# A change to a kernel

A Trainium2 kernel in raw Bass. Each change is traced through the code before it is run; then its result is given, and at the end why.

## The inputs

From the reference program:

~~~python
kernel_name = 'mk_flamingo_gated_d1_seqx_r2_9a1a53'
~~~

The reference program's inputs, by name, type and shape:

~~~text
x: float32 [8, 512, 512]
ctx_1024: float32 [8, 512, 512]
g_xattn: float32 [1]
g_ffn: float32 [1]
L0_xattn_w_sim: float32 [1536]
L0_xattn_b_sim: float32 [1]
L0_xattn_W_qv: float32 [2048, 512]
L0_xattn_b_qv: float32 [512]
L0_ffn_Wq: float32 [512, 512]
L0_ffn_Wk: float32 [512, 512]
L0_ffn_Ws: float32 [512, 40]
L0_ffn_Wd: float32 [512, 40]
L0_ffn_Wv: float32 [5, 512, 64]
L0_ffn_Wo: float32 [5, 64, 512]
~~~

## The kernel

This version passes the check below. Parts that the changes do not touch are left out, as marked.

~~~python
from contextlib import ExitStack
from dataclasses import dataclass
import concourse.bass as bass
from concourse import mybir
F32 = mybir.dt.float32
F32R = mybir.dt.float32r
I32 = mybir.dt.int32
BF16 = mybir.dt.bfloat16
ALU = mybir.AluOpType
ACT = mybir.ActivationFunctionType
AX_X = mybir.AxisListType.X
P = 128
# ... lines 13 to 15 left out
    both, diff, var, guess = work[:, 0:2], work[:, 2], work[:, 3], work[:, 4]
# ... lines 17 to 77 left out
def cross_attention(nc, block, both, x, ctx, ctx_t, g_xattn, w_sim, w_sim_cols, b_sim, w_qv, b_qv, x1, w_vsd, wq, wk):
    B, T, D = x.shape
    NT, ND = T // P, D // P
    assert NT == ND == 4
    with ExitStack() as mem:
        def sb(name, shape, dt=F32):
            return mem.enter_context(nc.sbuf_tensor(name, shape, dt))
        def sem(name):
            return mem.enter_context(nc.semaphore(name))
# ... lines 87 to 125 left out
        ps_s = mem.enter_context(nc.psum_tensor("ps_s", [P, 2, T], F32))
# ... lines 127 to 364 left out
        turned_e = [ps_t[:]] + [bank.rearrange("p (k t) -> p k t", k=ND) for bank in (ps_s[:, 0, :], ps_s[:, 1, :], ps_b[:])]
# ... lines 366 to 368 left out
        turned_y = [ps_h[:, 0, :], ps_s[:, 0, :], ps_s[:, 1, :], ps_t[:].rearrange("p k t -> p (k t)")]
        @block.scalar
        def _(act):
# ... lines 372 to 405 left out
            def softmax_exp(b, t):
# ... lines 407 to 409 left out
                act.activation(a_sb[:, t % 2, :], ps_s[:, t % 2, :], ACT.Exp, bias=nmax[:, t:t + 1],
# ... lines 411 to 531 left out
        def _(dve):
# ... lines 533 to 618 left out
            def row_max(b, t):
                dve.wait_ge(s_ready, b * NT + t + 1)
                dve.tensor_reduce(nmax[:, t:t + 1], ps_s[:, t % 2, :], AX_X, ALU.max, negate=True).then_inc(
# ... lines 622 to 807 left out
        def _(pe):
# ... lines 809 to 836 left out
            def scores(b, t, first=False):
# ... lines 838 to 850 left out
                product(ps_s[:, t % 2, :], lambda l, k: es_t2[:, l, k, t * P:(t + 1) * P],
# ... lines 852 to 912 left out
                for part in range(2):
                    feats(b, 2, part)
                    if not more:
                        turn_y(2 * part)
                        turn_y(2 * part + 1)
            def softmax(b, first):
                scores(b, 0, first)
                if not first:
                    scores(b, 1, False)
                    feats(b - 1, *LAST_FEATS[0])
                    scores(b, 2, False)
                    turn_a(b, 0, False)
                    turn_a(b, 1, False)
                    scores(b, 3, False)
                    feats(b - 1, *LAST_FEATS[1])
                    feats(b - 1, *LAST_FEATS[2])
                    turn_a(b, 2, False)
                    turn_a(b, 3, False)
                    turn_totals(b)
                    feats(b - 1, *LAST_FEATS[3])
                    return
                scores(b, 1, True)
                first_dots(0)
                fill(4)
                scores(b, 2, True)
                turn_a(b, 0, True)
                scores(b, 3, True)
                turn_a(b, 1, True)
                turn_a(b, 2, True)
                first_dots(1)
                fill(4)
                first_dots(2)
                fill(3)
                turn_a(b, 3, True)
                fill(4)
                first_dots(NT - 1)
            pe.wait_ge(stats_done, 1)
            fill(18)
            turn_e(0, 0, True)
            turn_e(0, 1, True)
            fill(8)
            softmax(0, True)
            first_feats(0, True, True)
            softmax(1, False)
            with pe.Fori(1, B - 1) as b:
                first_feats(b, True)
                softmax(b + 1, False)
            first_feats(B - 1, False)
            for t, part in LAST_FEATS:
                feats(B - 1, t, part)
def expert_attention(nc, block, both, x1, g_ffn, wk, wo, out):
    B, T, D = x1.shape
    NT, ND = T // P, D // P
    H, DH = 8, 64
    NV = wo.shape[0]
    E = NV // DH
    NL = H * E
    NX = NV + 2 * NL
    PAIRS = H // 2
    KZ = -(-NV // P)
    SCALE = float(DH) ** -0.5
    assert NT == ND == 4 and 2 * DH == P and H * DH == D
    LAST = KZ - 1
    HALF = NV - LAST * P
    assert 2 * HALF == P
    STEPS = H * NT
    BANKS = 4
    PAIR = 2 * NT
    ROUNDS = STEPS // BANKS
    SCORES, BEFORE, TURNS, BEHIND, AFTER = range(5)
    PLACES = range(5)
    def head_tile(n):
        return n // PAIR * 2 + n % 2, n % PAIR // 2
    AT = {}
    for t in range(NT):
        AT["turn_y", t] = ((-3, BEHIND), (-3, BEHIND), (-2, BEFORE), (-2, BEFORE))[t]
    for t in range(NT):
        AT["experts", t] = ((-2, BEFORE), (-2, BEHIND), (-2, BEHIND), (0, BEFORE))[t]
        AT["result", t] = ((12, BEFORE), (12, BEFORE), (12, BEHIND), (12, BEHIND))[t]
    for p in range(PAIRS):
# ... lines 993 to 1004 stand in the diff
    CUT = 5
    assert ROUNDS - CUT == 3
    HALVES = [(half, slice(half * NT // 2, half * NT // 2 + NT // 2)) for half in range(2)]
    assert all(CUT - ROUNDS <= n < CUT + ROUNDS for n, place in AT.values())
    FIRST_AT = {**AT, ("experts", 2): (-1, BEHIND), ("q", 2): (1, BEHIND), ("k", 2): (2, BEFORE),
                ("values", 0): (4, BEFORE)}
    def units_at(n, *places, table=AT):
        return [what for what, at in table.items() if at[0] == n and at[1] in places]
    RING = 3
    ORDER = [what for n in range(CUT, CUT + ROUNDS) for place in PLACES
             for what in units_at(n, place) + units_at(n - ROUNDS, place) if what[0] != "values"]
    AHEAD = [what for what in ORDER if AT[what][0] < CUT]
    assert len(ORDER) % RING == 0
    FIRST_IN = {("q", 0): ("experts", 2), ("k", 0): ("experts", 0), ("experts", 2): ("experts", 1)}
    FIRST_BEHIND = {("q", 0): None, ("k", 0): ("experts", 0), ("experts", 2): ("experts", 1), ("experts", 3): ("k", 0),
                    ("q", 1): ("experts", 2), ("q", 2): ("q", 0)}
    def bank_of(what, first=False):
        return ORDER.index(FIRST_IN.get(what, what) if first else what) % RING
    with ExitStack() as mem:
        def sb(name, shape, dt=F32):
            return mem.enter_context(nc.sbuf_tensor(name, shape, dt))
        def sem(name):
            return mem.enter_context(nc.semaphore(name + "_2"))
        ident, x1_norm, x1_stats, stage, spare = both.ident, both.x1_norm, both.x1_stats, both.stage, both.spare
        wk2 = sb("wk2", [P, 2, ND, D], F32R)
        wq2 = both.c_t2
        wx2 = both.c_2[:, :, :, 0:NX]
        wo2 = sb("wo2", [P, 2, KZ, D], F32R)
        y_t2 = both.es_t2
        q2 = sb("q2", [P, 2, 2, T], F32R)
        k2 = sb("k2", [P, 2, 2, T], F32R)
        pt = sb("pt", [P, 4, NT, T])
        z_t2 = sb("z_t2", [P, 2, KZ, T], F32R)
        z_all = sb("z", [P, NT, KZ * P])
        z = z_all[:, :, 0:NV]
        xv = sb("xv", [P, NT, E, DH])
        logits = sb("logits", [P, 2, E, NT * H])
        beaten = sb("beaten", [P, 2, E, E, NT * H], BF16)
        halves = sb("halves", [P, 2 * E, 2, NT * H], BF16)
        pick = sb("pick", [P, 2, E, NT, H])
        sig = sb("sig", [P, E, NT * H])
        coef = sb("coef", [P, H, NT, E])
        v_acc = spare[:, 0].rearrange("p q (t a k) -> p q t a k", t=NT, a=2)
        probs = both.tmp
        x_res, (o_t, v_tmp) = both.x_sb, (spare[:, 1, i, :] for i in range(2))
        v_tmp = v_tmp.rearrange("p (t a k) -> p t a k", t=NT, a=2)
        z_tmp = sb("z_tmp", [P, 2, NT, E, DH])
        gate = sb("gate_2", [P, 1])
        gate_raw = sb("gate_raw_2", [P, 1])
        norm = sb("norm", [P, 2, NT])
        last_mean = sb("last_mean", [P, NT])
        last_work = sb("last_work", [P, 5, NT])
        nmax = sb("nmax_2", [P, STEPS])
        den = sb("den_2", [P, H, NT])
        rden = sb("rden_2", [P, H, NT])
        ps_s = mem.enter_context(nc.psum_tensor("ps_s_2", [P, BANKS, T], F32))
        ps_o = mem.enter_context(nc.psum_tensor("ps_o_2", [P, T], F32))
        ps_r = mem.enter_context(nc.psum_tensor("ps_r_2", [P, RING, D], F32))
        gate_loaded = sem("gate_loaded")
        cleared = sem("cleared")
        gate_ready = sem("gate_ready")
        x1_loaded = sem("x1_loaded")
        xres_loaded = sem("xres_loaded")
        out_stored = sem("out_stored")
        wo_loaded = [sem(f"wo_loaded{k}") for k in range(KZ)]
        w_hi = {name: sem(name + "_hi") for name in ("wk", "wo")}
        w_lo = {"wx": both.wx_lo, "wq": both.wq_lo, **{name: sem(name + "_lo") for name in ("wk", "wo")}}
        y_act, yt_ps, yt_hi, yt_lo = both.y_act, both.yt_ps, both.yt_hi, both.yt_lo
        norm_ready = sem("norm_ready")
        last_newton = sem("last_newton")
        ex_ps = sem("ex_ps")
        xv_ready = sem("xv_ready")
        logits_ready = sem("logits_ready")
        compared = sem("compared")
        gates = sem("gates")
        sig_exp = sem("sig_exp")
        pick_ready = sem("pick_ready")
        mask_ready = sem("mask_ready")
        q_ps = sem("q_ps")
        q_hi = sem("q_hi")
        q_lo = sem("q_lo")
        k_ps = sem("k_ps")
        k_hi = sem("k_hi")
        k_lo = sem("k_lo")
        v_steps = sem("v_steps")
        s_ready = sem("s_ready")
        nmax_ready = sem("nmax_ready")
        p_exp = sem("p_exp")
        pt_ps = sem("pt_ps")
        pt_ready = sem("pt_ready")
        o_ps = sem("o_ps")
        o_ready = sem("o_ready")
        to_ps = sem("to_ps")
        rden_ready = sem("rden_ready")
        coef_ready = sem("coef_ready")
        z_dve = sem("z_dve")
        z_pool = sem("z_pool")
        z_copied = sem("z_copied")
        z_ready = sem("z_ready")
        z_last = sem("z_last")
        zt_ps = sem("zt_ps")
        zt_hi = sem("zt_hi")
        zt_lo = sem("zt_lo")
        res_ps = sem("res_ps")
        out_ready = sem("out_ready")
        z_more = [place.rearrange("p k t -> p (k t)")[:, 0:NT * NV].rearrange("p (t e k) -> p t e k", t=NT, e=E)
                  for place in (stage[:], pt[:, 0], pt[:, 1])]
        z_by_expert = z.rearrange("p t (e k) -> p t e k", e=E)
        def last_product(h):
            return z_more[h - 4] if 4 <= h < H - 1 else z_tmp[:, h % 2]
# ... lines 1115 to 1121 stand in the diff
        x1_dram = x1.rearrange("b (t p) d -> b p t d", p=P)
        out_dram = out.rearrange("b (t p) d -> b p t d", p=P)
        weights = {"wk": wk2, "wo": wo2}
        WEIGHT_TILES = [(name, k) for name in ("wk", "wo") for k in range(KZ if name == "wo" else ND)]
        def of(dram, b):
            return dram[bass.ds(b, 1)].rearrange("o p t d -> (o p) t d")
        def own_rows(name, half, k):
            return slice(0, HALF if (name, half, k) == ("wo", 1, LAST) else P)
        def weight_tile(name, half, k):
            return weights[name][own_rows(name, half, k), half, k, :]
        wo_raw = z_tmp[:].rearrange("p a t e k -> p (a t e k)")[:, 0:KZ * D].rearrange("p (k n) -> p k n", k=KZ)
        raw = {"wk": probs, "wo": wo_raw}
        def passing(name, half, k):
            return raw[name][own_rows(name, half, k), k, :]
        WO_HI_AT = CUT - ROUNDS + 1
        WO_LO_AT = WO_HI_AT + 1
        def first_end(eng):
            eng.wait_ge(both.feat_ps, B * NT)
            eng.wait_ge(both.x1_ready, B * NT)
        def take_weight_lo(eng, name, k):
            eng.wait_ge(w_hi[name], k + 1)
            eng.tensor_tensor(weight_tile(name, 1, k), passing(name, 1, k),
                              weights[name][own_rows(name, 1, k), 0, k, :].bitcast(F32),
                              ALU.subtract).then_inc(w_lo[name], 1)
        def head_rows(a):
            return slice(a * DH, a * DH + DH)
        COMPARISONS, GATES = 2 * (E - 1), 5
        V_STEPS = 2 * E - 1
        POOL_SUMS, LAST_PAIR = H - 3, PAIRS - 1
        @block.sync
        def _(sp):
            def load_x1(b):
                sp.dma_start(stage[:], of(x1_dram, b)).then_inc(x1_loaded, 16)
            def load_residual(b):
                sp.dma_start(x_res[:], of(x1_dram, b)).then_inc(xres_loaded, 16)
            def store(b):
                for t in range(NT):
                    sp.wait_ge(out_ready, NT + b * NT + t + 1)
                    sp.dma_start(of(out_dram, b)[:, t, :], x_res[:, t, :]).then_inc(out_stored, 16)
            def steady(b, more):
                if more:
                    sp.wait_ge(yt_ps, b * NT + 2 * NT)
                    load_x1(b + 2)
                store(b)
                sp.wait_ge(out_stored, (b + 1) * NT * 16)
                load_residual(b + 1)
            first_end(sp)
            for k in range(LAST):
                sp.dma_start(passing("wo", 0, k), wo[k * P:(k + 1) * P, :]).then_inc(wo_loaded[k], 16)
            for place in (0, HALF):
                sp.dma_start(wo_raw[place:place + HALF, LAST, :], wo[LAST * P:NV, :]).then_inc(wo_loaded[LAST], 16)
            sp.dma_start(gate_raw[:], g_ffn.partition_broadcast(P)).then_inc(gate_loaded, 16)
            sp.wait_ge(both.x1_stored, B * NT * 16)
            sp.wait_ge(both.x1_stats_done, B * NT)
            load_residual(0)
            sp.wait_ge(yt_ps, NT)
            load_x1(1)
            with sp.Fori(0, B - 2) as b:
                steady(b, True)
            steady(B - 2, False)
            for t in range(NT - 1):
                sp.wait_ge(out_ready, NT + (B - 1) * NT + t + 1)
                sp.dma_start(of(out_dram, B - 1)[:, t, :], x_res[:, t, :]).then_inc(out_stored, 16)
            for half, cols in enumerate(LAST_COLS):
                sp.wait_ge(out_ready, NT + B * NT + half)
                sp.dma_start(of(out_dram, B - 1)[:, NT - 1, cols], x_res[:, NT - 1, cols]).then_inc(out_stored, 16)
            sp.wait_ge(out_stored, (B * NT + 1) * 16)
        @block.gpsimd
        def _(pool):
            for k in range(ND):
                take_weight_lo(pool, "wk", k)
            first_end(pool)
            pool.memset(beaten[:], 0.0).then_inc(cleared, 1)
            pool.wait_ge(cleared, 1)
            pool.memset(wo2[HALF:P, 1, LAST, :].bitcast(F32), 0.0).then_inc(cleared, 1)
            def mix_values(b, p, first=False):
                count = (b * PAIRS + p) * V_STEPS
                if p == 0:
                    pool.wait_ge(pick_ready, b + 1)
                    pool.wait_ge(xv_ready, b * NT + NT)
                    if first:
                        pool.wait_ge(w_lo["wx"], ND)
                if not first:
                    pool.wait_ge(o_ps, b * PAIRS - PAIRS + p + 1)
# ... lines 1206 to 1223 left out
            def rest(b, first=False):
                for p in range(1, PAIRS):
                    mix_values(b, p, first)
                for p in range(LAST_PAIR - 1):
# ... lines 1228 to 1237 left out
            with pool.Fori(0, B - 2) as b:
                mix_sums(b, LAST_PAIR - 1)
                mix_values(b + 1, 0)
                rest(b + 1)
            mix_sums(B - 2, LAST_PAIR - 1)
            for p in range(PAIRS):
# ... lines 1244 to 1246 left out
            pool.wait_ge(coef_ready, B * PAIRS)
# ... lines 1248 to 1250 left out
        def _(act):
# ... lines 1252 to 1264 left out
            def scores_exp(b, n, first):
# ... lines 1266 to 1269 left out
                act.activation(probs[:, n % BANKS, :], ps_s[:, n % BANKS, :], ACT.Exp, bias=nmax[:, n:n + 1],
                               accum_out=den[:, h, t:t + 1]).then_inc(p_exp, 1)
            def probs_copy(b, n, first):
                h, t = head_tile(n)
                act.wait_ge(pt_ps, b * STEPS + n + 1)
                if t == 0 and (h >= 4 or not first):
                    act.wait_ge(o_ps, b * PAIRS + h // 2 - 1)
                act.activation(pt[:, h % 4, :, t * P:(t + 1) * P],
                               ps_s[:, n % BANKS, :].rearrange("p (k t) -> p k t", k=NT), ACT.Copy).then_inc(pt_ready, 1)
            def out_copy(b, p, first):
                act.wait_ge(o_ps, b * PAIRS + p + 1)
                if p or not first:
                    act.wait_ge(to_ps, b * PAIRS + p)
                act.activation(o_t[:], ps_o[:], ACT.Copy).then_inc(o_ready, 1)
            def part_hi(b, name, n, first):
                ps = ps_r[:, bank_of((name, n), first), :]
                if name == "turn_y":
                    act.wait_ge(yt_ps, b * NT + n + 1)
                    if n == 0 and not first:
                        act.wait_ge(k_ps, b * PAIRS)
                    act.activation(y_t2[:, 0, :, n * P:(n + 1) * P], ps.rearrange("p (k t) -> p k t", k=ND),
                                   ACT.Copy).then_inc(yt_hi, 1)
                elif name == "experts":
                    act.wait_ge(ex_ps, b * NT + n + 1)
                    if n == 0 and not first:
                        act.wait_ge(v_steps, b * PAIRS * V_STEPS)
# ... lines 1296 to 1301 left out
                elif name == "q":
                    act.wait_ge(q_ps, b * PAIRS + n + 1)
                    act.activation(q2[:, n % 2, 0, :], ps, ACT.Copy, scale=SCALE).then_inc(q_hi, 1)
                elif name == "k":
                    act.wait_ge(k_ps, b * PAIRS + n + 1)
# ... lines 1307 to 1313 left out
            def step(b, n, place, first=False):
                if place == SCORES:
                    if n in OUT_AT and not first:
                        out_copy(b, OUT_AT.index(n), first)
# ... lines 1318 to 1322 left out
                    if n in OUT_AT and first:
                        out_copy(b, OUT_AT.index(n), first)
                elif place == BEFORE:
                    units_hi(b, units_at(n, BEFORE, table=FIRST_AT if first else AT), first)
# ... lines 1327 to 1335 left out
                elif place == BEHIND:
                    if n == NORMALISE_AT and not first:
                        normalise(b, (2, 3))
                    units_hi(b, units_at(n, BEHIND, AFTER, table=FIRST_AT if first else AT), first)
# ... lines 1340 to 1343 left out
            def out_copy_half(half):
                act.wait_ge(o_ps, B * PAIRS + half)
                if half == 0:
                    act.wait_ge(to_ps, B * PAIRS - 1)
                cols = half_cols(half)
                act.activation(o_t[:, cols], (ps_s[:, 0] if half else ps_o)[:, half_cols(0)], ACT.Copy).then_inc(o_ready, 1)
# ... lines 1350 to 1352 left out
            def turned_z_hi(half, k):
                act.wait_ge(zt_ps, (B - 1 + half) * KZ + k + 1)
                act.activation(z_t2[:, int(k == LAST), k, half_cols(half)], ps_s[:, 1 + k, half_cols(0)],
# ... lines 1356 to 1396 left out
        def _(dve):
# ... lines 1398 to 1409 left out
            def row_max(b, n):
                dve.wait_ge(s_ready, b * STEPS + n + 1)
                dve.tensor_reduce(nmax[:, n:n + 1], ps_s[:, n % BANKS, :], AX_X, ALU.max, negate=True).then_inc(nmax_ready, 1)
            def mix_product(b, h):
                p, a = h // 2, h % 2
                if a == 0:
                    dve.wait_ge(to_ps, b * PAIRS + p + 1)
                    dve.wait_ge(coef_ready, b * PAIRS + p + 1)
                if 3 <= h < 2 * LAST_PAIR + 2:
                    dve.wait_ge(z_pool, b * POOL_SUMS + min(h - 2, POOL_SUMS))
                ps = ps_r[:, bank_of(("turn_o", p)), :].rearrange("p (t a k) -> p t a k", t=NT, a=2)
                out = z_tmp[:, h % 2] if h else z.rearrange("p t (e k) -> p t e k", e=E)
                shape = [P, NT, E, DH]
                dve.tensor_tensor(out, ps[:, :, a, :].unsqueeze(2).broadcast_to(shape),
                                  coef[:, h].unsqueeze(3).broadcast_to(shape), ALU.mult).then_inc(z_dve, 1)
            def mix_sum(b, h):
                dve.wait_ge(z_dve, b * H + h + 1)
                if h == 2 * LAST_PAIR:
# ... lines 1428 to 1435 left out
                dve.reciprocal(rden[:, heads, :], den[:, heads, :]).then_inc(rden_ready, 1)
            def coefficients(b, p):
                heads = slice(2 * p, 2 * p + 2)
                dve.wait_ge(rden_ready, b * PAIRS + p + 1)
                if p == 0:
                    dve.wait_ge(mask_ready, b + 1)
                dve.tensor_tensor(coef[:, heads], pick[:, 1, :, :, heads].rearrange("p e t h -> p h t e"),
                                  rden[:, heads, :].unsqueeze(3).broadcast_to([P, 2, NT, E]),
                                  ALU.mult).then_inc(coef_ready, 1)
            def part_lo(b, name, n, first):
                ps = ps_r[:, bank_of((name, n), first), :]
                if name == "turn_y":
                    cols = slice(n * P, (n + 1) * P)
                    dve.wait_ge(yt_hi, b * NT + n + 1)
                    dve.tensor_tensor(y_t2[:, 1, :, cols], ps.rearrange("p (k t) -> p k t", k=ND),
                                      y_t2[:, 0, :, cols].bitcast(F32), ALU.subtract).then_inc(yt_lo, 1)
                elif name == "q":
                    dve.wait_ge(q_hi, b * PAIRS + n + 1)
                    dve.scalar_tensor_tensor(q2[:, n % 2, 1, :], ps, SCALE, q2[:, n % 2, 0, :].bitcast(F32), ALU.mult,
                                             ALU.subtract).then_inc(q_lo, 1)
                elif name == "k":
                    dve.wait_ge(k_hi, b * PAIRS + n + 1)
                    dve.tensor_tensor(k2[:, n % 2, 1, :], ps, k2[:, n % 2, 0, :].bitcast(F32),
                                      ALU.subtract).then_inc(k_lo, 1)
                elif name == "turn_z":
                    dve.wait_ge(zt_hi, b * KZ + n + 1)
                    rows, high = (slice(HALF, P), 1) if n == LAST else (slice(0, P), 0)
                    dve.tensor_tensor(z_t2[rows, 1, n, :], ps[rows], z_t2[rows, high, n, :].bitcast(F32),
                                      ALU.subtract).then_inc(zt_lo, 1)
                elif name == "result":
                    if n == 0:
                        dve.wait_ge(xres_loaded, b * 16 + 16)
                        dve.wait_ge(gate_ready, 1)
                    dve.wait_ge(res_ps, b * NT + n + 1)
                    dve.scalar_tensor_tensor(x_res[:, n, :], ps, gate[:, 0:1], x_res[:, n, :],
                                             ALU.mult, ALU.add).then_inc(out_ready, 1)
            def compare(b):
                dve.wait_ge(logits_ready, b * NT + NT)
                square = beaten[:].rearrange("p s k j g -> p s (k j) g")
                for d in range(1, E):
                    early, late = logits[:, :, 0:E - d, :], logits[:, :, d:E, :]
                    for first_place, other, than, order in ((d, late, early, ALU.is_gt), (d * E, early, late, ALU.is_ge)):
                        places = square[:, :, bass.ds(first_place, E - d, step=E + 1), :]
                        dve.tensor_tensor(places, other, than, order).then_inc(compared, 1)
            def count_better(b):
                dve.wait_ge(compared, (b + 1) * COMPARISONS)
                rows = beaten[:].rearrange("p s k j g -> p (s k) j g")
                dve.tensor_tensor(halves[:], rows[:, :, 0:2, :], rows[:, :, 2:4, :], ALU.add).then_inc(gates, 1)
                dve.wait_ge(gates, b * GATES + 1)
                dve.tensor_tensor(halves[:, :, 0, :], halves[:, :, 0, :], halves[:, :, 1, :], ALU.add).then_inc(gates, 1)
                dve.wait_ge(sig_exp, b + 1)
                dve.wait_ge(gates, b * GATES + 2)
                dve.tensor_tensor(logits[:].rearrange("p s k g -> p (s k) g"), halves[:, :, 0, :], rows[:, :, 4, :],
                                  ALU.add).then_inc(gates, 1)
            def count_values(b):
                dve.tensor_scalar(sig[:], sig[:], 1.0, None, ALU.add).then_inc(gates, 1)
            def invert(b):
                dve.wait_ge(gates, b * GATES + 4)
                dve.reciprocal(sig[:], sig[:]).then_inc(gates, 1)
            def route_values(b, first):
                dve.wait_ge(gates, b * GATES + GATES)
                if not first:
                    dve.wait_ge(v_steps, b * PAIRS * V_STEPS)
                dve.scalar_tensor_tensor(pick[:, 0].rearrange("p e t h -> p e (t h)"), logits[:, 0], 1.5, sig[:],
                                         ALU.is_lt, ALU.mult).then_inc(pick_ready, 1)
                if not first:
                    dve.wait_ge(coef_ready, b * PAIRS)
                dve.tensor_scalar(pick[:, 1].rearrange("p e t h -> p e (t h)"), logits[:, 1], 1.5, None,
                                  ALU.is_lt).then_inc(mask_ready, 1)
            def step(b, n, place, first=False):
                if place == SCORES:
                    if n == NORMALISE_AT and not first:
                        take_norm(b)
                    for p in range(PAIRS):
                        if n == 2 * p + 2:
                            row_sums(b, p)
                    if 0 <= n < ROUNDS:
                        for tile in range(n * BANKS, n * BANKS + BANKS):
                            row_max(b, tile)
                    if n == 1:
# ... lines 1516 to 1524 stand in the diff
                    if n in COEFFICIENTS_AT:
                        coefficients(b, COEFFICIENTS_AT.index(n))
                elif place == TURNS:
                    if n == LAST_SUMS_AT[0]:
                        mix_sum(b, H - 2)
                    if n == 0:
                        if first:
                            dve.wait_ge(cleared, 2)
                        compare(b)
# ... lines 1534 to 1540 stand in the diff
                        part_lo(b, name, i, first)
            def last_mix(h, pair_turned):
                p, a = h // 2, h % 2
                if a == 0:
                    dve.wait_ge(to_ps, (B - 1) * PAIRS + p + 1)
                    dve.wait_ge(coef_ready, (B - 1) * PAIRS + p + 1)
                if h == 3:
                    dve.wait_ge(z_last, 1)
                shape = [P, NT, E, DH]
                dve.tensor_tensor(last_product(h), pair_turned[:, :, a, :].unsqueeze(2).broadcast_to(shape),
                                  coef[:, h].unsqueeze(3).broadcast_to(shape), ALU.mult).then_inc(z_dve, 1)
            def last_mix_half(half, tiles, a):
                h = H - 2 + a
                if a == 0:
                    dve.wait_ge(to_ps, B * PAIRS + half)
                    dve.wait_ge(coef_ready, B * PAIRS)
                elif half == 0:
                    dve.wait_ge(z_pool, (B - 1) * POOL_SUMS + 1)
                bank = ps_o if half else ps_r[:, bank_of(("turn_o", LAST_PAIR))]
                turned = bank[:, half_cols(0)].rearrange("p (t a k) -> p t a k", t=NT // 2, a=2)
                shape = [P, NT // 2, E, DH]
                dve.tensor_tensor(last_product(h)[:, tiles], turned[:, :, a, :].unsqueeze(2).broadcast_to(shape),
                                  coef[:, h, tiles].unsqueeze(3).broadcast_to(shape), ALU.mult).then_inc(z_dve, 1)
            def last_add(h, tiles, products, sums):
                dve.wait_ge(z_dve, (B - 1) * H + products)
                if sums:
                    dve.wait_ge(z_last, sums)
                dve.tensor_tensor(z_by_expert[:, tiles], z_by_expert[:, tiles], last_product(h)[:, tiles],
                                  ALU.add).then_inc(z_last, 1)
            def turned_z_lo(half, k):
                dve.wait_ge(zt_hi, (B - 1 + half) * KZ + k + 1)
                rows, high = (slice(HALF, P), 1) if k == LAST else (slice(0, P), 0)
                cols = half_cols(half)
                dve.tensor_tensor(z_t2[rows, 1, k, cols], ps_s[rows, 1 + k, half_cols(0)],
                                  z_t2[rows, high, k, cols].bitcast(F32), ALU.subtract).then_inc(zt_lo, 1)
            def last_result(b, t):
                if t == 0:
                    dve.wait_ge(xres_loaded, b * 16 + 16)
                dve.wait_ge(res_ps, b * NT + t + 1)
                dve.scalar_tensor_tensor(x_res[:, t, :], last_bank(t), gate[:, 0:1], x_res[:, t, :], ALU.mult,
                                         ALU.add).then_inc(out_ready, 1)
            def last_rounds(b):
                tiles = range((CUT + 1) * BANKS, STEPS)
                (first, first_tiles), (second, second_tiles) = HALVES
                everything = slice(0, NT)
                last_add(1, everything, 2, 0)
                row_sums(b, 2)
                for n in tiles[:BANKS]:
                    row_max(b, n)
                coefficients(b, 2)
                for h in (2, 3):
                    last_mix(h, turned_pair(1))
                last_add(2, everything, 3, 1)
                for n in tiles[BANKS:]:
                    row_max(b, n)
                last_mix(4, turned_pair(2))
                row_sums(b, 3)
                coefficients(b, 3)
                last_mix(5, turned_pair(2))
                for a in range(2):
                    last_mix_half(first, first_tiles, a)
                dve.wait_ge(z_pool, b * POOL_SUMS + 2)
                last_add(5, first_tiles, 6, 2)
                last_add(6, first_tiles, 7, 3)
                last_add(7, first_tiles, 8, 4)
                last_mix_half(second, second_tiles, 0)
                for k in range(KZ):
                    turned_z_lo(first, k)
                last_mix_half(second, second_tiles, 1)
                dve.wait_ge(z_pool, b * POOL_SUMS + 3)
                last_add(6, second_tiles, 9, 5)
                last_add(7, second_tiles, 10, 6)
                last_result(b, 0)
                for k in range(KZ):
                    turned_z_lo(second, k)
                for t in range(1, NT - 1):
                    last_result(b, t)
                for half, cols in enumerate(LAST_COLS):
                    dve.wait_ge(res_ps, B * NT + half)
                    dve.scalar_tensor_tensor(x_res[:, NT - 1, cols], ps_s[:, half, cols], gate[:, 0:1],
# ... lines 1621 to 1641 left out
        def _(pe):
            pe.wait_ge(yt_lo, NT)
            pe.wait_ge(both.hc_ready, B)
            def wait_read(b, what):
# ... lines 1646 to 1651 left out
                elif name == "q":
                    pe.wait_ge(q_lo, b * PAIRS + n + 1)
                elif name == "k":
                    pe.wait_ge(k_lo, b * PAIRS + n + 1)
                elif name == "turn_o":
# ... lines 1657 to 1661 left out
            def wait_bank(b, what, first, last):
# ... lines 1663 to 1666 left out
                place = ORDER.index(what) - RING
                while True:
# ... lines 1669 to 1673 left out
                    place -= RING
                    if first and place < 0:
                        return
            def shared(b, name, n, first, last):
# ... lines 1678 to 1682 left out
                ps = ps_r[:, bank_of((name, n), first), :]
                wait_bank(b, (name, n), first, last)
                if name == "turn_y":
                    pe.wait_ge(y_act, b * NT + n + 1)
                    for k in range(ND):
                        end = pe.transpose(ps[:, k * P:(k + 1) * P], stage[:, n, k * P:(k + 1) * P], ident[:])
                    end.then_inc(yt_ps, 1)
                elif name in "qk":
# ... lines 1691 to 1695 left out
                    for m, (k, l, r) in enumerate(every):
                        end = pe.matmul(ps, w2[:, l, k, n * P:(n + 1) * P], y_t2[:, r, k, :], start=m == 0,
                                        stop=m == len(every) - 1)
                    end.then_inc(q_ps if name == "q" else k_ps, 1)
                elif name == "experts":
# ... lines 1701 to 1704 left out
                    for m, (k, l, r) in enumerate(every):
                        end = pe.matmul(ps[:, 0:NX], y_t2[:, l, k, n * P:(n + 1) * P], wx2[:, r, k, :], start=m == 0,
                                        stop=m == len(every) - 1)
                    end.then_inc(ex_ps, 1)
                elif name == "turn_o":
                    pe.wait_ge(o_ready, b * PAIRS + n + 1)
                    for t in range(NT):
                        end = pe.transpose(ps[:, t * P:(t + 1) * P], o_t[:, t * P:(t + 1) * P], ident[:])
                    end.then_inc(to_ps, 1)
                elif name == "turn_z":
# ... lines 1715 to 1718 left out
                    for t in range(NT):
                        end = pe.transpose(ps[:, t * P:(t + 1) * P], z_all[:, t, n * P:(n + 1) * P], ident[:])
                    end.then_inc(zt_ps, 1)
                else:
# ... lines 1723 to 1726 left out
                    for m, (k, l, r) in enumerate(every):
                        if n == 0 and m % len(PASSES) == 0:
                            pe.wait_ge(zt_lo, b * KZ + k + 1)
                        end = pe.matmul(ps, z_t2[:, l, k, n * P:(n + 1) * P], wo2[:, r, k, :],
                                        start=m == 0, stop=m == len(every) - 1)
                    end.then_inc(res_ps, 1)
            def scores(b, n, first):
                p, t = n // PAIR, n % PAIR // 2
                if n % PAIR == 0:
                    pe.wait_ge(q_lo, b * PAIRS + p + 1)
                    pe.wait_ge(k_lo, b * PAIRS + p + 1)
                if n >= BANKS or not first:
                    pe.wait_ge(pt_ready, b * STEPS + n + 2 - BANKS)
                for m, (l, r) in enumerate(PASSES):
                    for a in range(2):
                        end = pe.matmul(ps_s[:, (n + a) % BANKS, :], q2[head_rows(a), p % 2, l, t * P:(t + 1) * P],
                                        k2[head_rows(a), p % 2, r, :], start=m == 0, stop=m == len(PASSES) - 1)
                        if m == len(PASSES) - 1:
                            end.then_inc(s_ready, 1)
            def turn_probs(b, n):
                pe.wait_ge(p_exp, b * STEPS + n + 1)
                for k in range(NT):
                    end = pe.transpose(ps_s[:, n % BANKS, k * P:(k + 1) * P], probs[:, n % BANKS, k * P:(k + 1) * P],
                                       ident[:])
                end.then_inc(pt_ps, 1)
            def values(b, p, first):
                pe.wait_ge(pt_ready, b * STEPS + PAIR * p + PAIR)
                pe.wait_ge(v_steps, (b * PAIRS + p + 1) * V_STEPS)
                if p or not first:
                    pe.wait_ge(o_ready, b * PAIRS + p)
                for k in range(NT):
                    for a in range(2):
                        end = pe.matmul(ps_o[head_rows(a), :], v_acc[:, p, k, a, :], pt[:, p % 2 * 2 + a, k, :],
                                        start=k == 0, stop=k == NT - 1)
                end.then_inc(o_ps, 1)
            def step(b, n, place, first=False, last=False):
# ... lines 1763 to 1769 left out
                for what in units_at(n, place, table=FIRST_AT if first else AT):
                    shared(b, *what, first, last)
            def values_half(half):
                p = LAST_PAIR
                pe.wait_ge(pt_ready, B * STEPS - BANKS + half * BANKS)
                if half == 0:
                    pe.wait_ge(v_steps, B * PAIRS * V_STEPS)
                    pe.wait_ge(o_ready, B * PAIRS - 1)
                out = ps_s[:, 0] if half else ps_o
                for k in range(NT):
                    for a in range(2):
                        end = pe.matmul(out[head_rows(a), half_cols(0)], v_acc[:, p, k, a, :],
                                        pt[:, p % 2 * 2 + a, k, half_cols(half)], start=k == 0, stop=k == NT - 1)
                end.then_inc(o_ps, 1)
            def turn_o_half(half, tiles):
                pe.wait_ge(o_ready, B * PAIRS + half)
                if half == 0:
                    wait_bank(B - 1, ("turn_o", LAST_PAIR), False, True)
                out = ps_o if half else ps_r[:, bank_of(("turn_o", LAST_PAIR))]
                for i in range(NT // 2):
                    t = tiles.start + i
                    end = pe.transpose(out[:, i * P:(i + 1) * P], o_t[:, t * P:(t + 1) * P], ident[:])
                end.then_inc(to_ps, 1)
            def turn_z_half(half, tiles):
                for k in range(KZ):
# ... lines 1795 to 1800 left out
                    for i in range(NT // 2):
                        end = pe.transpose(ps_s[:, 1 + k, i * P:(i + 1) * P],
                                           z_all[:, tiles.start + i, k * P:(k + 1) * P], ident[:])
                    end.then_inc(zt_ps, 1)
            def last_result(b, t, parts=(0, 1)):
# ... lines 1806 to 1810 left out
                for m, (k, l, r) in enumerate(every):
# ... lines 1812 to 1815 left out
                    end = pe.matmul(last_bank(t), z_t2[:, l, k, t * P:(t + 1) * P], wo2[:, r, k, :], start=m == 0,
                                    stop=m == len(every) - 1)
                if 1 in parts:
                    end.then_inc(res_ps, 1)
            def last_rounds(b):
# ... lines 1821 to 1824 left out
                shared(b, "turn_o", 1, False, True)
# ... lines 1826 to 1830 left out
                shared(b, "turn_o", 2, False, True)
# ... lines 1832 to 1848 left out
                for half, cols in enumerate(LAST_COLS):
                    for m, (k, l, r) in enumerate(every):
                        end = pe.matmul(ps_s[:, half, cols], z_t2[:, l, k, t * P:(t + 1) * P], wo2[:, r, k, cols],
                                        start=m == 0, stop=m == len(every) - 1)
                    end.then_inc(res_ps, 1)
# ... lines 1854 to 1864 left out
def program(nc, x, ctx, ctx_t, g_xattn, g_ffn, w_sim, w_sim_cols, b_sim, w_qv, b_qv, wq, wk, w_vsd, wo, x1, out):
    B, T, D = x.shape
    NT, ND = T // P, D // P
    with ExitStack() as mem:
        def sb(name, shape, dt=F32):
            return mem.enter_context(nc.sbuf_tensor(name, shape, dt))
        def sem(name):
            return mem.enter_context(nc.semaphore(name))
        x1_norm, x1_stats = sb("x1_norm", [P, 2, B * NT]), sb("x1_stats", [P, NT, 6])
        sb("fill", [P, 8])
        both = Both(
            x1_norm=x1_norm, x1_stats=x1_stats, ident=sb("ident", [P, P]),
            x_sb=sb("x_sb", [P, NT, D]), stage=sb("stage", [P, NT, D]), spare=sb("spare", [P, 2, ND, D]),
            tmp=sb("tmp", [P, ND, T]), c_t2=sb("c_t2", [P, 2, ND, T], F32R), c_2=sb("c_2", [P, 2, NT, D], F32R),
            es_t2=sb("es_t2", [P, 2, ND, T], F32R), feat_ps=sem("feat_ps"), hc_ready=sem("hc_ready"),
            et_lo=sem("et_lo"), xb_ready=sem("xb_ready"),
# ... lines 1881 to 1887 left out
def kernel(x, ctx_1024, g_xattn, g_ffn, L0_xattn_w_sim, L0_xattn_b_sim, L0_xattn_W_qv, L0_xattn_b_qv,
# ... lines 1889 to 1894 left out
    D = x.shape[2]
# ... lines 1896 to 1923 left out
~~~

## The check

Each version is built for the chip and then run in the instruction-level simulator with its race detector on. The run must end, and the outputs must be finite and agree with the reference within bounds. A version can fail by a data race, a semaphore race, a deadlock, NaN or inf, wrong values, a read of memory that it has not written, or a refusal by the build. The simulator fills memory that was never written with NaN and refuses most reads of bytes that still belong to an earlier tile.

## Change 1, to the kernel above

~~~diff
--- before.py
+++ after.py
@@ -993,12 +993,12 @@
         AT["q", p] = ((-1, BEFORE), (0, BEHIND), (2, BEFORE), (3, BEFORE))[p]
         AT["k", p] = ((-1, BEFORE), (1, BEFORE), (2, BEHIND), (5, BEFORE))[p]
         AT["values", p] = ((3, AFTER), (5, AFTER), (7, BEHIND), (9, BEHIND))[p]
-        AT["turn_o", p] = ((5, BEFORE), (7, BEFORE), (9, BEFORE), (10, BEFORE))[p]
+        AT["turn_o", p] = ((5, BEHIND), (7, BEHIND), (9, BEFORE), (10, BEFORE))[p]
     for k in range(KZ):
         AT["turn_z", k] = (11, BEHIND)
     OUT_AT = (4, 6, 8, 10)
     COEFFICIENTS_AT = (3, 5, 7, 8)
-    PRODUCTS_AT = (5, 7, 9, 10)
+    PRODUCTS_AT = [AT["turn_o", p] for p in range(PAIRS)]
     LAST_SUMS_AT = (10, 11)
     NORMALISE_AT = -3
     COPY_LAST_AT = 11
@@ -1115,7 +1115,10 @@
         def turned_pair(p):
             return ps_r[:, bank_of(("turn_o", p)), :].rearrange("p (t a k) -> p t a k", t=NT, a=2)
         def last_bank(t):
-            return ps_s[:, 0, :] if t == NT - 1 else ps_r[:, bank_of(("turn_o", t + 1)), :]
+            if t == NT - 1:
+                return ps_s[:, 0, :]
+            middle, end = bank_of(("turn_o", 1)), bank_of(("turn_o", LAST_PAIR))
+            return ps_r[:, (middle, sum(range(RING)) - middle - end, end)[t], :]
         LAST_COLS = [slice(half * D // 2, half * D // 2 + D // 2) for half in range(2)]
         def half_cols(half):
             return slice(half * T // 2, half * T // 2 + T // 2)
@@ -1516,9 +1519,7 @@
                         invert(b)
                         route_values(b, first)
                 elif place == BEFORE:
-                    if n in PRODUCTS_AT:
-                        for h in range(2):
-                            mix_product(b, 2 * PRODUCTS_AT.index(n) + h)
+                    products(b, n, BEFORE)
                     if n == LAST_SUMS_AT[1]:
                         mix_sum(b, H - 1)
                     units_lo(b, units_at(n, BEFORE, table=FIRST_AT if first else AT), first)
@@ -1534,7 +1535,12 @@
                         count_better(b)
                         count_values(b)
                 elif place == BEHIND:
+                    products(b, n, BEHIND)
                     units_lo(b, units_at(n, BEHIND, AFTER, table=FIRST_AT if first else AT), first)
+            def products(b, n, place):
+                if (n, place) in PRODUCTS_AT:
+                    for h in range(2):
+                        mix_product(b, 2 * PRODUCTS_AT.index((n, place)) + h)
             def units_lo(b, units, first):
                 for name, i in units:
                     if name != "values" and not (first and name == "turn_y"):
~~~

### Trace

1. The diff, hunk by hunk.
   - `AT["turn_o", 0]` and `AT["turn_o", 1]` go from BEFORE to BEHIND in rounds 5 and 7. This reorders `ORDER`, and so the banks of `ps_r`.
   - `PRODUCTS_AT` becomes (round, place) pairs.
   - `last_bank` picks `ps_r` banks by a new rule for t = 0, 1, 2.
   - DVE `step` BEFORE calls `products(b, n, BEFORE)`. BEHIND calls `products(b, n, BEHIND)` ahead of `units_lo`. `products` is a new helper.
   - No buffer, shape or semaphore is added.

2. Constants. `rows[:, :, 0:2]`, `2:4` and `4` give E = 5, so NV = 320, KZ = 3, LAST = 2, HALF = 64. STEPS = 32, ROUNDS = 8, CUT = 5. New `ORDER`, with bank = index % 3:
   - 0 k3, 1 to0, 2 ty0, 3 ty1, 4 ty2, 5 ty3, 6 ex0, 7 ex1, 8 ex2
   - 9 q0, 10 k0, 11 to1, 12 ex3, 13 q1, 14 to2, 15 k1, 16 to3, 17 q2
   - 18 k2, 19 q3, 20-22 tz0-2, 23-26 r0-r3.

   That is 27 entries, and 27 % 3 = 0 satisfies the assert. Previously to0 was 0, k3 1, to1 9, q0 10, k0 11. So the changes are k3 1→0, to0 0→1, to1 0→2, q0 1→0, k0 2→1.

3. Do the first-batch tables still fit? `FIRST_IN` names ex2, ex0 and ex1 as hosts, still banks 2, 0, 1.
   - First-batch order is ex0 b0, ex1 b1, q0 b2, k0 b0, ex2 b1, ex3 b0, q1 b1, k1 b0, q2 b2, k2 b0, q3 b1.
   - The real predecessors are ex0 for k0, ex1 for ex2, k0 for ex3, ex2 for q1 and q0 for q2. These are exactly `FIRST_BEHIND`.
   - k1 follows index 12 (ex3), k2 follows 15 (k1), q3 passes 16 to reach 13 (q1). The tables hold.

4. Batch 0 crossing from prologue to round 5: k3 writes bank 0, last used by k2; to0 writes bank 1, last used by q3. The ring predecessors r1 and r2 belong to a batch that does not exist. Is the true reader ordered?
   - For k2, `scores` at n = 16 waits `k_lo` for pair 2, before k3.
   - For q3, DVE reads it in round 3, then does `row_max` of round 4. ACT `exp` uses that `nmax`, and PE `turn_probs` waits `p_exp` before round 5's BEHIND.
   - DVE is strict FIFO per the Trainium skill's PSUM page, with the increments attached to the instructions, so the chain covers both banks.

5. Steady round 5. PE: k3 (BEFORE), to0 then ty0, ty1 (BEHIND); round 6 gives ty2.
   - to0 waits `o_ready`, fed by `out_copy` at ACT's round 4.
   - ty1 (3) follows k3, read at DVE's round 5 BEFORE.
   - ty2 (4) follows to0, read by products 0 and 1 in round 5 BEHIND. There DVE calls `products` before `units_lo`, so the product waits only for a `to_ps` that PE issues before ty0.
   - `coefficients(b, 0)` ran at round 3. No cycle.

6. ACT `out_copy(b, 1)` at round 6 waits `to_ps` ≥ 4b+1, given by to0 in round 5 BEHIND. PE `values(1)` at (5, AFTER) needs only `o_ready` ≥ 4b+1, already given. That is consistent.

7. Steady round 7. The dictionary inserts turn_o 1 before values 2, so BEHIND on PE is to1, then `values(b, 2)`.
   - to1 waits `o_ready` ≥ 4b+2 from round 6.
   - values 2 waits that same count and does not need to1.
   - ACT's round 8 copy waits `to_ps` ≥ 4b+2. Satisfied.

8. to1 and to2 now share bank 2. Indices 11 and 14 are adjacent in the ring, so `wait_bank` for to2 starts at `ORDER.index(what) - RING` = 11, which is to1. Its readers are products 2 and 3 in DVE's round 7 BEHIND; to2 comes in round 9.
   - Product 3 waits `z_pool` ≥ 5b+1. Pool's sums for pair 0 depend on product 1, issued in round 5.
   - The printed waits of Pool's preceding `mix_values` concern the previous batch's `o_ps` and, for pair 0, this batch's `pick_ready` and `xv_ready`. The `turn_o` branch of `wait_read` is left out, so its exact count cannot be confirmed.

9. Other ring pairs: to1 (11) follows ex2 (8), in round 6 BEHIND; ex3 (12) follows q0 (9); q1 (13) follows k0 (10); q0 and k0 follow ex0 and ex1. Each earlier unit is issued and read in an earlier place.

10. `products` keys. The list is [(5, BEHIND), (7, BEHIND), (9, BEFORE), (10, BEFORE)]. At (5, BEHIND) the index is 0, giving h = 0, 1; at (10, BEFORE) h = 6, 7. At n = 10 BEFORE the product precedes `units_lo`, as before. The `def` after `step` is bound before any call. Product 0 writes `z`, whose old PE reader was passed when DVE handled turn_z of the earlier batch through `zt_hi`. Each product is emitted once.

11. Last batch, shared bank. PE `shared(b, "turn_o", 2, False, True)` must now follow products 2 and 3. DVE runs `row_max` for tiles 24-27, `coefficients(b, 2)`, `last_mix` 2 and 3, and only then `row_max` for 28-31. One cycle would be PE putting to2 before scores 24-27. `last_mix(2)` needs to1, which comes after those maxima in DVE's order. PE's lines around it are left out; nothing printed shows such a placement.

12. `last_add(1, everything, 2, 0)` expects products 0 and 1 before `last_rounds`, so round 5's BEHIND place must run for the last batch. The driver is left out. PE's values 1 at (5, AFTER) also has to run there, so a full walk of the places is consistent with the printed structure.

13. `last_bank`: middle = 2, end = 1, giving (2, 3-2-1 = 0, 1). t = 0, 1, 2 take banks 2, 0, 1, all distinct; t = 3 keeps `ps_s[:, 0]`. With the old rule t = 0 and t = 1 would both have used bank 2.
    - Bank 2's last reader is `last_mix(5)`. `last_add(5, first_tiles, 6, 2)` waits `z_dve` for it. The first-half z is then finished, turned, and gives the `z_t2` that result 0 reads.
    - Bank 0's last holder is k3, whose `k_lo` is waited at scores n = 24.
    - Bank 1 held to3's first half, read by `last_mix_half(first)` before the second-half z that t = 2 needs.

    DVE reads through the same `last_bank(t)`, so writer and reader agree.

14. Weighing. No printed line yields a race, cycle or wrong bank. The riskiest new access is to2 into bank 2 over to1. It is closed by `place = ORDER.index(what) - RING` reaching to1, whose products DVE issues two rounds earlier. Residual risk lies in the unprinted last-batch order. The version is expected to pass.

Verdict before the run: it passes the check (chance of passing: 82 in 100).

### Result

The version passed the check.

## Why change 1 passed

A near version failed with a data race:

~~~text
PsumBankConflict: PSUM bank conflict (core 0): DVE READ(ps_r_2) and the earlier PE WRITE(ps_r_2) both use PSUM bank 7, partitions 0-31, and nothing orders them: the earlier instruction is PE instruction #6069 and engine DVE is only synchronized with PE instructions through #6063.
Prior Instruction I-5645 :  PE Matmult out=[dt.float32@ps_r_2_set+1024:[[1536, 128], [1, 512]]] in=[dt.float32r@wo2_set+512:[[3072, 128], [1, 512]], dt.float32r@z_t2_set+2176:[[3072, 128], [1, 128]]] start_tensor_calc=False stop_tensor_calc=False tile_size=(128, 128) tile_position=(0, 0) 
[cut]
~~~

From that version to this one:

~~~diff
--- before.py
+++ after.py
@@ -1116,5 +1116,8 @@
             return ps_r[:, bank_of(("turn_o", p)), :].rearrange("p (t a k) -> p t a k", t=NT, a=2)
         def last_bank(t):
-            return ps_s[:, 0, :] if t == NT - 1 else ps_r[:, bank_of(("turn_o", t + 1)), :]
+            if t == NT - 1:
+                return ps_s[:, 0, :]
+            middle, end = bank_of(("turn_o", 1)), bank_of(("turn_o", LAST_PAIR))
+            return ps_r[:, (middle, sum(range(RING)) - middle - end, end)[t], :]
         LAST_COLS = [slice(half * D // 2, half * D // 2 + D // 2) for half in range(2)]
         def half_cols(half):
~~~

Moving `turn_o` 1 to (7, BEHIND) shifts it in `ORDER` from index 9 to 11, so `bank_of(("turn_o", 1))` goes from 0 to 2. `turn_o` 2 stays at index 14, also bank 2, and `turn_o` 3 at 16, bank 1. The old `last_bank`, `bank_of(("turn_o", t + 1))`, would then give banks 2, 2, 1 for t = 0, 1, 2, where it used to give 0, 2, 1.

The near version kept that line. Its message names a PE write at `ps_r_2_set+1024`, which is 2 × 512, bank index 2. The `z_t2_set+2176` operand is 1536 + 512 + 128: l = 1, k = 1, t = 1. So PE was accumulating result 1. The unnamed DVE read is likely `last_result(b, 0)`, which waits `res_ps` only for result 0, so result 1's matmuls are unordered with it. That two engines may not use one PSUM bank unordered is in the message and in the Trainium skill's PSUM page.

The passing version takes `(middle, sum(range(RING)) - middle - end, end)[t]` = (2, 0, 1), three distinct banks. Result 1 goes to bank 0, last held by k 3, whose `k_lo` PE waits in `scores` at n = 24. The steady rounds keep their order because `wait_bank` starts from `ORDER.index(what) - RING`.

On a chip. No chip run of this version is shown, and a pass in the simulator leaves that open.

The trace in hindsight. The forecast was right. Step 13 decided it: it found banks 2, 0, 1 and that the old rule puts t = 0 and t = 1 both in bank 2, which is the near version's fault.

Step 5, "waits only for a `to_ps`", is false: `mix_product` also waits `coef_ready` ≥ 4b+1 there. Step 6, "needs only `o_ready` ≥ 4b+1", is false: `values` 1 also waits `pt_ready` ≥ 32b+16 and `v_steps` ≥ (4b+2) × 9. Neither changes the verdict.

Steps 3, 4, 8, 11 and 12 lean in part on left-out lines: the body of `wait_bank`, the `turn_o` branch of `wait_read`, PE's last-batch order, the Pool sums and the driver. The pass settles in the simulator that these give no race or deadlock.

To carry over. When a schedule table also determines PSUM banks, recompute every bank derived from it after moving an entry, including formulas elsewhere that assume different entries land in different banks. Check that consecutive results do not share a bank while the earlier one is still being read.
